# A change to a kernel

A Trainium2 kernel in raw Bass. Each change is traced through the code before it is run; then its result is given, and at the end why.

## The inputs

The reference program's inputs, by name, type and shape:

~~~text
dense_ctx: float32 [1024, 16]
ids: int32 [1024, 39]
tbl_0: float32 [1000, 16]
tbl_1: float32 [125000, 16]
tbl_2: float32 [1000, 16]
tbl_3: float32 [1000, 16]
tbl_4: float32 [1000, 16]
tbl_5: float32 [12500, 16]
tbl_6: float32 [1250, 16]
tbl_7: float32 [1000, 16]
tbl_8: float32 [1000, 16]
tbl_9: float32 [1000, 16]
tbl_10: float32 [1250, 16]
tbl_11: float32 [1000, 16]
tbl_12: float32 [1000, 16]
tbl_13: float32 [1000, 16]
tbl_14: float32 [12500, 16]
tbl_15: float32 [1000, 16]
tbl_16: float32 [125000, 16]
tbl_17: float32 [12500, 16]
tbl_18: float32 [1250, 16]
tbl_19: float32 [1000, 16]
tbl_20: float32 [1250, 16]
tbl_21: float32 [1250, 16]
tbl_22: float32 [12500, 16]
tbl_23: float32 [12500, 16]
tbl_24: float32 [12500, 16]
tbl_25: float32 [12500, 16]
tbl_26: float32 [12500, 16]
tbl_27: float32 [125000, 16]
tbl_28: float32 [1000, 16]
tbl_29: float32 [1000, 16]
tbl_30: float32 [1250, 16]
tbl_31: float32 [12500, 16]
tbl_32: float32 [1250, 16]
tbl_33: float32 [1000, 16]
tbl_34: float32 [12500, 16]
tbl_35: float32 [1000, 16]
tbl_36: float32 [1000, 16]
tbl_37: float32 [12500, 16]
tbl_38: float32 [125000, 16]
W_top1: float32 [400, 512]
b_top1: float32 [512]
W_top2: float32 [512, 256]
b_top2: float32 [256]
W_top3: float32 [256, 1]
L0_rec_W0: float32 [128, 1521]
L0_rec_b0: float32 [128]
L0_rec_W1: float32 [128, 4992]
L0_rec_b1: float32 [128]
L0_rec_W2: float32 [128, 4992]
L0_rec_b2: float32 [128]
~~~

## The kernel

This version passes the check below. Lines that stand in the diff are not repeated here, as marked.

~~~python
import concourse.bass as bass
from concourse import mybir
from contextlib import ExitStack
B, F, D, H = 1024, 39, 16, 128
BT = 128
T = B // BT
COLS = BT * D
N = 512
Q = COLS // N
JJ, KK = 8, 16
NG = (F + JJ - 1) // JJ
NM = H // KK
ND = 3
NT0 = (F // 2 + 1 + ND - 1) // ND
P0 = ND * F
# ... lines 16 to 25 stand in the diff
NP = GROUPS // 2
NX = (F * D + 127) // 128
# ... lines 28 to 44 stand in the diff
    AX = mybir.AxisListType
    x0_rows = nc.dram_tensor("x0_rows", [T, ROWS, COLS], fp32)
    x1_rows = nc.dram_tensor("x1_rows", [T, Q, H, N], fp32)
    ctx = ExitStack()
    with ctx:
        def sb(name, shape, dt=fp32):
            return ctx.enter_context(nc.sbuf_tensor(name, shape, dt))
        def pb(name, shape):
# ... lines 53 to 63 stand in the diff
        eye = sb("eye", [128, 128])
# ... lines 65 to 86 stand in the diff
        x2_ps = pb("x2_ps", [H, 2, N])
        x2_turn_ps = pb("x2_turn_ps", [128, N])
        x0_turn_ps = pb("x0_turn_ps", [128, N])
        g_ps = pb("g_ps", [128, 2, N])
        mlp_ps = pb("mlp_ps", [128, N])
        weights_loaded = sem("weights_loaded")
# ... lines 93 to 98 stand in the diff
        emb_gathered = sem("emb_gathered")
        emb_turned = sem("emb_turned")
        x0_kept = sem("x0_kept")
        x0_stored = sem("x0_stored")
        x0_cols_loaded = sem("x0_cols_loaded")
# ... lines 104 to 111 stand in the diff
        x1_stored = [sem(f"x1_stored{s}") for s in range(2)]
        x1_summed = sem("x1_summed")
        z1_made = sem("z1_made")
        pair_turned = sem("pair_turned")
        x2_turned_kept = sem("x2_turned_kept")
        diag_made = sem("diag_made")
        g_made = sem("g_made")
        g_kept = sem("g_kept")
        z3_made = sem("z3_made")
        z3_kept = sem("z3_kept")
        h1_made = sem("h1_made")
        h1_kept = sem("h1_kept")
        h2_made = sem("h2_made")
        h2_kept = sem("h2_kept")
# ... lines 126 to 132 stand in the diff
            def load_l0(t, q):
                cols = slice(q * N, (q + 1) * N)
                for delta in range(ND):
                    rows = slice(F * delta, F * (delta + 1))
                    sp.dma_start(l0_left[rows, :].unsqueeze(1),
                                 x0_rows[bass.ds(t, 1), 0:F, cols].rearrange("o f n -> f o n")).then_inc(l0_loaded, 16)
# ... lines 139 to 158 stand in the diff
                full, rest = wrap * D // 128, wrap * D % 128
                for rows, g0, ng, at in ((128, 0, NX - 1, 0), (XLAST, NX - 1, 1, 0),
                                         (128, 0, full, F), (rest, full, 1, F)):
                    dst = x0_rows[bass.ds(t, 1), at:at + 1, 0:BT]
                    sp.dma_start(
# ... lines 164 to 208 stand in the diff
            tile(T - 1, last=True)
            sp.wait_ge(y_kept, T)
            sp.dma_start(y_out[:, (T - 1) * BT:], y_sb[:, :]).then_inc(y_stored, 16)
            sp.wait_ge(y_stored, 16 * T)
        @block.gpsimd
        def _(pool):
            nc.gpsimd.memset(eye[:, :], 0.0).then_inc(eye_made, 1)
            pool.wait_ge(eye_made, 1)
            nc.gpsimd.affine_select(out=eye[:, :], in_=eye[:, :], compare_op=ALU.not_equal, fill=1.0, base=0,
                                    pattern=[[-1, 128]], channel_multiplier=1).then_inc(eye_made, 1)
            def gather(row, arrived, semaphore):
                pool.dma_start(ids_sb[:, :], ids[bass.ds(row, BT), :]).then_inc(semaphore, 16)
                pool.wait_ge(eye_made, 2)
                pool.wait_ge(semaphore, arrived)
                for f in range(F):
                    pool.indirect_dma_start(
                        out=emb[:, f, :], out_offset=None, in_=tables[f],
                        in_offset=bass.IndirectOffsetOnAxis(ap=ids_sb[:, f:f + 1], axis=0),
                    ).then_inc(emb_gathered, 16)
            gather(0, 16, first_ids_loaded)
            with pool.Fori(16, 16 * (T - 1) + 1, 16) as t16:
                pool.wait_ge(emb_turned, t16 // 16)
                gather(t16 * (BT // 16), t16, ids_loaded)
        @block.scalar
        def _(act):
            def keep_x0(t):
                act.wait_ge(emb_turned, t + 1)
                if not isinstance(t, int) or t > 0:
                    act.wait_ge(x0_stored, 64 * t)
                nc.scalar.activation(x0_turned[:, 0:NX - 1, :], g_ps[:, 0, :].rearrange("p (g b) -> p g b", b=BT), ACT.Copy)
                nc.scalar.activation(x0_turned[0:XLAST, NX - 1, :], g_ps[0:XLAST, 1, 0:BT], ACT.Copy).then_inc(x0_kept, 1)
            def keep_x1(t, q, used, early=False):
                act.wait_ge(products_used, used)
                if not early:
                    act.wait_ge(x1_stored[q % 2], 16 * (2 * t + q // 2))
                    act.wait_ge(x1_summed, Q * t + q - 1)
                nc.scalar.activation(x1[:, q % 2, :], x1_ps[:, :], ACT.Identity, bias=bias[:, 0:1]).then_inc(x1_kept, 1)
            def keep_x2(t, q, last=False):
                act.wait_ge(products_used, items_made(t, q * CI + CI - 1, last))
                nc.scalar.activation(x2[:, q * N:(q + 1) * N], x2_ps[:, q % 2, :], ACT.Identity,
                                     bias=bias[:, 1:2]).then_inc(x2_kept, 1)
            def tail(n, h):
                if 1 <= h <= NP:
                    p = h - 1
                    act.wait_ge(pair_turned, NP * n + p + 1)
                    nc.scalar.activation(x2_turned[:, p % 2, :, :], x2_turn_ps[:, 0:2 * H].rearrange("p (i h) -> p i h", i=2),
                                         ACT.Copy).then_inc(x2_turned_kept, 1)
                if 2 <= h <= NP + 1:
                    p = h - 2
                    act.wait_ge(g_made, NP * n + p + 1)
                    nc.scalar.activation(
                        g_sb[:, :, :].rearrange("k j (b c) -> k c j b", c=GROUPS)[:, 2 * p:2 * p + 2, :, :],
                        g_ps[:, :, 0:FS * SB].rearrange("k i (j b) -> k i j b", b=SB), ACT.Copy).then_inc(g_kept, 1)
                if h == NP + 2:
                    act.wait_ge(z3_made, n + 1)
                    nc.scalar.activation(z3[:, :], mlp_ps[:, 0:BT], ACT.Identity, bias=bias[:, 3:4]).then_inc(z3_kept, 1)
                if h == NP + 3:
                    act.wait_ge(h1_made, n + 1)
                    for m in range(C1):
                        last = nc.scalar.activation(h1[:, m, :], mlp_ps[:, m * BT:(m + 1) * BT], ACT.Relu,
                                                    bias=bias[:, 4 + m:5 + m])
                    last.then_inc(h1_kept, 1)
                if h == NP + 4:
                    act.wait_ge(h2_made, n + 1)
                    for m in range(C2):
                        last = nc.scalar.activation(h2[:, m, :], mlp_ps[:, m * BT:(m + 1) * BT], ACT.Relu,
                                                    bias=bias[:, 4 + C1 + m:5 + C1 + m])
                    last.then_inc(h2_kept, 1)
                if h == NP + 5:
                    act.wait_ge(y_made, n + 1)
# ... lines 279 to 291 stand in the diff
                            keep_x1(t, q + 1, items_made(t, i, last), early=first and q == 0)
                        else:
                            keep_x1(t + 1, 0, items_made(t, i, last))
                    if i % 2 == 1:
                        h = i // 2
                        if h == 0 and not last:
                            keep_x0(t + 1)
                        if not first:
                            tail(t - 1, h)
                        if h == NP + 1:
                            keep_x2(t, 0, last)
                    if i % CI == CI - 1 and q > 0:
                        keep_x2(t, q, last)
            tile(0, first=True)
            with act.Fori(1, T - 1) as t:
                tile(t)
            tile(T - 1, last=True)
            for h in range(1, NP + 6):
                tail(T - 1, h)
# ... lines 311 to 317 stand in the diff
                                    AX.X, ALU.add).then_inc(mask_made, 1)
            dve.wait_ge(mask_made, 1)
# ... lines 320 to 340 stand in the diff
                    dve.wait_ge(pair_turned, NP * n + p + 1)
                    for i in range(2):
                        last = nc.vector.tensor_tensor(
                            x0_diag[:, p % 2, i, 0:F, :],
                            x0_turn_ps[:, i * F:(i + 1) * F].unsqueeze(2).broadcast_to([128, F, SB]),
                            x0_diag[:, p % 2, i, F, :].unsqueeze(1).broadcast_to([128, F, SB]), ALU.mult)
                    last.then_inc(diag_made, 1)
            def sum_x1(t, q):
                dve.wait_ge(x1_kept, Q * t + q + 1)
                nc.vector.tensor_reduce(z1_parts[:, q, :], x1[:, q % 2, :].rearrange("h (d b) -> h b d", b=BT),
                                        AX.X, ALU.add).then_inc(x1_summed, 1)
            def sum_z1(t):
                dve.wait_ge(x1_summed, Q * t + Q)
                if not isinstance(t, int) or t > 0:
# ... lines 355 to 392 stand in the diff
        def _(pe):
            mm = nc.tensor.matmul
            def turn_emb(t):
                pe.wait_ge(emb_gathered, 16 * F * (t + 1))
                flat = emb[:, :, :].rearrange("b f d -> b (f d)")
                for g in range(NX):
                    rows = XLAST if g == NX - 1 else 128
# ... lines 400 to 426 stand in the diff
                    if p == 0:
                        pe.wait_ge(x2_kept, Q * (n + 1))
                        pe.wait_ge(x0_cols_loaded, 16 * (n + 1))
                    else:
                        pe.wait_ge(x2_turned_kept, NP * n + p)
                        pe.wait_ge(diag_made, NP * n + p)
                    for i in range(2):
                        nc.tensor.transpose(x2_turn_ps[:, i * H:(i + 1) * H], x2[:, 2 * p + i::GROUPS], eye[:, :])
                    for i in range(2):
                        last = nc.tensor.transpose(x0_turn_ps[:, i * F:(i + 1) * F],
                                                   x0_cols[:, 2 * p + i::GROUPS], eye[0:F, 0:F])
                    last.then_inc(pair_turned, 1)
                if 2 <= h <= NP + 1:
                    p = h - 2
                    pe.wait_ge(x2_turned_kept, NP * n + p + 1)
                    pe.wait_ge(diag_made, NP * n + p + 1)
                    if p > 0:
                        pe.wait_ge(g_kept, NP * n + p)
                    for i in range(2):
                        last = mm(g_ps[:, i, 0:FS * SB], x2_turned[:, p % 2, i, :],
                                  x0_diag[:, p % 2, i, :, :].rearrange("p j b -> p (j b)"), start=True, stop=True)
                    last.then_inc(g_made, 1)
                if h == NP + 2:
                    pe.wait_ge(g_kept, NP * (n + 1))
                    for j in range(F):
                        last = mm(mlp_ps[:, 0:BT], w2_sb[:, j, :], g_sb[:, j, :], start=j == 0, stop=j == F - 1)
                    last.then_inc(z3_made, 1)
                if h == NP + 3:
                    pe.wait_ge(z3_kept, n + 1)
                    pe.wait_ge(z1_made, n + 1)
                    pe.wait_ge(dense_loaded, 16 * (n + 1))
                    for m in range(C1):
                        out = mlp_ps[:, m * BT:(m + 1) * BT]
# ... lines 460 to 466 stand in the diff
                    for m in range(C2):
                        for k in range(C1):
                            last = mm(mlp_ps[:, m * BT:(m + 1) * BT], wt2_sb[:, k, 128 * m:128 * (m + 1)], h1[:, k, :],
                                      start=k == 0, stop=k == C1 - 1)
                    last.then_inc(h2_made, 1)
                if h == NP + 5:
                    pe.wait_ge(h2_kept, n + 1)
                    for k in range(C2):
                        last = mm(mlp_ps[0:1, 0:BT], wt3_sb[:, k:k + 1], h2[:, k, :], start=k == 0, stop=k == C2 - 1)
                    last.then_inc(y_made, 1)
                if h == NP + 6:
# ... lines 478 to 497 stand in the diff
                            turn_emb(t + 1)
                        if h == 1 and not last:
                            pe.wait_ge(x0_kept, t + 2)
                        if not first:
                            tail(t - 1, h)
            tile(0, first=True)
            with pe.Fori(1, T - 1) as t:
                tile(t)
            tile(T - 1, last=True)
            for h in range(1, NP + 6):
                tail(T - 1, h)
def kernel(**inputs):
    import numpy as np
    import concourse.bacc as bacc
    from concourse.bass_utils import run_bass_kernel_spmd
    W0 = np.asarray(inputs["L0_rec_W0"]).reshape(H, F, F)
    W1 = np.asarray(inputs["L0_rec_W1"]).reshape(H, F, H)
    W2 = np.asarray(inputs["L0_rec_W2"]).reshape(H, F, H)
    Wt1 = np.asarray(inputs["W_top1"])
    Wt2 = np.asarray(inputs["W_top2"])
    j = np.arange(F)[None, :, None]
    delta = np.arange(NT0)[None, None, :] * ND + np.arange(ND)[:, None, None]
    k = (j + delta) % F
    j = np.broadcast_to(j, k.shape)
    w0a = np.zeros((ND, F, NT0, H), W0.dtype)
    w0b = np.zeros((ND, F, NT0, H), W0.dtype)
    once = np.broadcast_to(delta <= F // 2, k.shape)
    both = once & np.broadcast_to(delta > 0, k.shape)
    w0a[once] = W0[:, j[once], k[once]].T
# ... lines 527 to 540 stand in the diff
        "wt1": Wt1[:3 * H].reshape(3, H, M1).transpose(1, 0, 2),
        "wt1d": Wt1[3 * H:],
        "bt1": np.asarray(inputs["b_top1"]).reshape(C1, 128).T,
        "wt2": Wt2.reshape(C1, 128, M2).transpose(1, 0, 2),
        "bt2": np.asarray(inputs["b_top2"]).reshape(C2, 128).T,
        "wt3": np.asarray(inputs["W_top3"]).reshape(C2, 128).T,
    }
    for f in range(F):
        arrays[f"tbl_{f}"] = np.asarray(inputs[f"tbl_{f}"])
    nc = bacc.Bacc("TRN2", target_bir_lowering=False, num_devices=1)
    aps = {}
    for name in arrays:
        arrays[name] = np.ascontiguousarray(arrays[name])
        aps[name] = nc.dram_tensor(f"in_{name}", arrays[name].shape, mybir.dt.from_np(arrays[name].dtype),
# ... lines 555 to 560 stand in the diff
~~~

## The check

Each version is built for the chip and then run in the instruction-level simulator with its race detector on. The run must end, and the outputs must be finite and agree with the reference within bounds. A version can fail by a data race, a semaphore race, a deadlock, NaN or inf, wrong values, a read of memory that it has not written, or a refusal by the build. The simulator fills memory that was never written with NaN and refuses most reads of bytes that still belong to an earlier tile.

## Change 1, to the kernel above

~~~diff
--- before.py
+++ after.py
@@ -16,10 +16,13 @@
 ROWS = F + ND * NT0 - 1
 HALF = 4
 RING = 3
+SPLIT = 2
 CI = 2 * (NG + 1)
 ITEMS = Q * CI
-L0_ITEM = 2
-LEAD = 2
+L0_ITEMS = 2
+LG = (3, 2)
+LEAD = L0_ITEMS
+FIRST = (-CI, -CI + 1)
 FS = F + 1
 SB = BT // D
 GROUPS = BT // SB
@@ -28,17 +31,34 @@
 XLAST = F * D - 128 * (NX - 1)
 M1, M2 = 512, 256
 C1, C2 = M1 // 128, M2 // 128
-def hook_item(h):
-    return 2 * h + 1
 def items_made(t, i, last=False):
-    gone = 2 if last and i >= ITEMS - CI + L0_ITEM + 2 else 0
+    if isinstance(t, int) and t == 0 and i < 0:
+        return i - FIRST[0] + 1
+    gone = L0_ITEMS if last and i >= ITEMS - CI + L0_ITEMS else 0
     return LEAD + ITEMS * t + i + 1 - gone
 def is_l0(i):
-    return i % CI in (L0_ITEM, L0_ITEM + 1)
+    return i % CI < L0_ITEMS
 def skipped(i, last):
     return last and i >= ITEMS - CI and is_l0(i)
-def build(nc, ids, tables, dense_t, w0a, w0b, b0, w1, b1, w2, b2, wt1, wt1d, bt1, wt2, bt2, wt3, y_out):
+def slot_free(t, i, slots, last=False):
+    if isinstance(t, int) and t == 0 and i < slots:
+        return i + 1 if 0 <= i < LEAD else None
+    back = i - slots
+    while skipped(back, last):
+        back -= slots
+    return items_made(t, back, last)
+def before(t, i, last):
+    if isinstance(t, int) and t == 0 and i == 0:
+        return FIRST[-1]
+    return i - 1 - L0_ITEMS if skipped(i - 1, last) else i - 1
+def tiles_of(i):
+    n = NT0 - HALF if i % CI == 1 else HALF
+    return n, n - SPLIT
+def l1_item(i):
+    return divmod(i % CI - L0_ITEMS, NG)
+def build(nc, ids, tables, dense_t, w0a, w0b, b0, w1, w1s, b1, w2, b2, wt1, wt1d, bt1, wt2, bt2, wt3, y_out):
     fp32 = mybir.dt.float32
+    fp32r = mybir.dt.float32r
     i32 = mybir.dt.int32
     ALU = mybir.AluOpType
     ACT = mybir.ActivationFunctionType
@@ -53,11 +73,14 @@
             return ctx.enter_context(nc.psum_tensor(name, shape, fp32))
         def sem(name):
             return ctx.enter_context(nc.semaphore(name))
-        w0_sb = sb("w0_sb", [P0, NT0, H])
-        w1_sb = sb("w1_sb", [128, NG * NM, H])
+        w0_sb = sb("w0_sb", [P0, NT0 - 2 * SPLIT, H])
+        w0_hi = sb("w0_hi", [P0, 2 * SPLIT, H], fp32r)
+        w0_lo = sb("w0_lo", [P0, 2 * SPLIT, H], fp32r)
+        w1_sb = sb("w1_sb", [128, 2 * NG * (HALF - SPLIT), H])
+        w1_hi = sb("w1_hi", [128, 2 * NG * SPLIT, H], fp32r)
+        w1_lo = sb("w1_lo", [128, 2 * NG * SPLIT, H], fp32r)
         w2_sb = sb("w2_sb", [H, F, H])
         wt1_sb = sb("wt1_sb", [H, 3, M1])
-        wt1d_sb = sb("wt1d_sb", [D, M1])
         wt2_sb = sb("wt2_sb", [128, C1, M2])
         wt3_sb = sb("wt3_sb", [128, C2])
         bias = sb("bias", [128, 4 + C1 + C2])
@@ -65,22 +88,23 @@
         ids_sb = sb("ids_sb", [BT, F], i32)
         emb = sb("emb", [BT, F, D])
         x0_turned = sb("x0_turned", [128, NX, BT])
-        x0_cols = sb("x0_cols", [F, COLS])
+        shared = sb("shared", [128, COLS])
         x2 = sb("x2", [H, COLS])
         g_sb = sb("g_sb", [H, FS, BT])
         z1_parts = sb("z1_parts", [H, Q, BT])
         z1 = sb("z1", [H, BT])
         z3 = sb("z3", [H, BT])
-        dense_sb = sb("dense_sb", [D, BT])
         h1 = sb("h1", [128, C1, BT])
         h2 = sb("h2", [128, C2, BT])
         y_sb = sb("y_sb", [1, BT])
         l0_left = sb("l0_left", [P0, N])
         l0_right = sb("l0_right", [P0, NT0, N])
-        l1_left = sb("l1_left", [128, 2, NG, N])
-        l1_right = sb("l1_right", [128, 2, NM, N])
+        l1_left = sb("l1_left", [128, NG, N])
+        l1_right = sb("l1_right", [128, NM, N])
         x1 = sb("x1", [H, 2, N])
         products = sb("products", [128, RING, HALF, N])
+        products_hi = sb("products_hi", [128, 2, SPLIT, N], fp32r)
+        products_lo = sb("products_lo", [128, 2, SPLIT, N], fp32r)
         x2_turned = sb("x2_turned", [128, 2, 2, H])
         x0_diag = sb("x0_diag", [128, 2, 2, FS, SB])
         x1_ps = pb("x1_ps", [H, N])
@@ -93,6 +117,8 @@
         eye_made = sem("eye_made")
         mask_made = sem("mask_made")
         w0_folded = sem("w0_folded")
+        w_hi_made = sem("w_hi_made")
+        w_lo_made = sem("w_lo_made")
         b2_scaled = sem("b2_scaled")
         first_ids_loaded = sem("first_ids_loaded")
         ids_loaded = sem("ids_loaded")
@@ -104,8 +130,11 @@
         dense_loaded = sem("dense_loaded")
         l0_loaded = sem("l0_loaded")
         left_loaded = [sem(f"left_loaded{s}") for s in range(2)]
+        w1s_loaded = sem("w1s_loaded")
         right_loaded = [sem(f"right_loaded{s}") for s in range(2)]
         products_made = sem("products_made")
+        hi_made = sem("hi_made")
+        lo_made = sem("lo_made")
         products_used = sem("products_used")
         x1_kept = sem("x1_kept")
         x2_kept = sem("x2_kept")
@@ -126,7 +155,12 @@
         y_made = sem("y_made")
         y_kept = sem("y_kept")
         y_stored = sem("y_stored")
-        w0b_sb = x2[0:P0, 0:NT0 * H].rearrange("p (t h) -> p t h", t=NT0)
+        x0_cols = shared[0:F, :]
+        wt1d_sb = shared[64:64 + D, 0:M1]
+        dense_sb = shared[64:64 + D, M1:M1 + BT]
+        w0a_sb = x2[0:P0, 0:NT0 * H].rearrange("p (t h) -> p t h", t=NT0)
+        w0b_sb = x2[0:P0, NT0 * H:2 * NT0 * H].rearrange("p (t h) -> p t h", t=NT0)
+        w1s_sb = l1_right[:, :, :].rearrange("p m n -> p (m n)")[:, 0:2 * NG * SPLIT * H].rearrange("p (t h) -> p t h", h=H)
         block = ctx.enter_context(nc.Block())
         @block.sync
         def _(sp):
@@ -139,20 +173,23 @@
                     src = x0_rows[bass.ds(t, 1), delta:delta + 1, cols]
                     sp.dma_start(l0_right[rows, :, :],
                                  bass.AP(x0_rows, src.offset, [[COLS, F], [ND * COLS, NT0], [1, N]])).then_inc(l0_loaded, 16)
-            def load_left(t, q):
+            def load_left(t, q, part):
+                g0, ng = part * LG[0], LG[part]
                 for jj in range(JJ):
-                    src = x0_rows[bass.ds(t, 1), jj:jj + 1, q * N:(q + 1) * N]
-                    sp.dma_start(l1_left[KK * jj:KK * (jj + 1), q % 2, :, :],
-                                 bass.AP(x0_rows, src.offset, [[0, KK], [JJ * COLS, NG], [1, N]])
-                                 ).then_inc(left_loaded[q % 2], 16)
-            def load_right(t, q, stored):
-                s = q % 2
-                sp.dma_start(x1_rows[bass.ds(t, 1), q, :, :].rearrange("o h n -> h o n"), x1[:, s, :].unsqueeze(1)).then_inc(x1_stored[s], 16)
-                sp.wait_ge(x1_stored[s], stored)
+                    row = JJ * g0 + jj
+                    src = x0_rows[bass.ds(t, 1), row:row + 1, q * N:(q + 1) * N]
+                    sp.dma_start(l1_left[KK * jj:KK * (jj + 1), g0:g0 + ng, :],
+                                 bass.AP(x0_rows, src.offset, [[0, KK], [JJ * COLS, ng], [1, N]])
+                                 ).then_inc(left_loaded[part], 16)
+            def store_x1(t, q):
+                sp.dma_start(x1_rows[bass.ds(t, 1), q, :, :].rearrange("o h n -> h o n"),
+                             x1[:, q % 2, :].unsqueeze(1)).then_inc(x1_stored[q % 2], 16)
+            def load_right(t, q, half):
+                maps = slice(HALF * KK * half, HALF * KK * (half + 1))
                 for jj in range(JJ):
-                    sp.dma_start(l1_right[KK * jj:KK * (jj + 1), s, :, :],
-                                 x1_rows[bass.ds(t, 1), q, :, :].rearrange("o (m k) n -> (o k) m n", k=KK)
-                                 ).then_inc(right_loaded[s], 16)
+                    sp.dma_start(l1_right[KK * jj:KK * (jj + 1), HALF * half:HALF * (half + 1), :],
+                                 x1_rows[bass.ds(t, 1), q, maps, :].rearrange("o (m k) n -> (o k) m n", k=KK)
+                                 ).then_inc(right_loaded[half], 16)
             def store_x0(t):
                 sp.wait_ge(x0_kept, t + 1)
                 wrap = ROWS - F
@@ -164,45 +201,55 @@
                         bass.AP(x0_rows, dst.offset + g0 * 128 * BT, [[BT, rows], [128 * BT, ng], [1, BT]]),
                         x0_turned[0:rows, g0:g0 + ng, :],
                     ).then_inc(x0_stored, 16)
-            for dst, src in ((w0_sb[:, :, :], w0a), (w0b_sb, w0b), (bias[:, 0:1], b0), (bias[:, 1:2], b1),
+            sp.dma_start(w1s_sb, w1s).then_inc(w1s_loaded, 16)
+            for dst, src in ((w0a_sb, w0a), (w0b_sb, w0b), (bias[:, 0:1], b0), (bias[:, 1:2], b1),
                              (bias[:, 2:3], b2), (bias[:, 4:4 + C1], bt1), (bias[:, 4 + C1:4 + C1 + C2], bt2),
                              (w1_sb[:, :, :], w1), (w2_sb[:, :, :], w2), (wt1_sb[:, :, :], wt1),
-                             (wt1d_sb[:, :], wt1d), (wt2_sb[:, :, :], wt2), (wt3_sb[:, :], wt3)):
+                             (wt1d_sb, wt1d), (wt2_sb[:, :, :], wt2), (wt3_sb[:, :], wt3)):
                 sp.dma_start(dst, src).then_inc(weights_loaded, 16)
             store_x0(0)
             sp.wait_ge(x0_stored, 64)
             load_l0(0, 0)
-            load_left(0, 0)
+            for part in range(2):
+                load_left(0, 0, part)
             sp.wait_ge(products_made, LEAD)
             load_l0(0, 1)
             sp.wait_ge(x1_kept, 1)
-            load_right(0, 0, 16)
+            store_x1(0, 0)
+            sp.wait_ge(x1_stored[0], 16)
+            sp.wait_ge(w_lo_made, 2)
+            for half in range(2):
+                load_right(0, 0, half)
             def tile(t, first=False, last=False):
                 for q in range(Q):
                     i = q * CI
                     nt, nq = (t, q + 1) if q + 1 < Q else (t + 1, 0)
+                    nnt, nnq = (t, q + 2) if q + 2 < Q else (t + 1, q + 2 - Q)
+                    if not (last and q + 2 >= Q):
+                        sp.wait_ge(products_made, items_made(t, i + L0_ITEMS - 1))
+                        load_l0(nnt, nnq)
                     if not (last and q == Q - 1):
-                        if not (first and q == 0):
-                            sp.wait_ge(products_made, items_made(t, i - 1))
-                        load_left(nt, nq)
-                        nnt, nnq = (t, q + 2) if q + 2 < Q else (t + 1, q + 2 - Q)
-                        if not (last and q + 2 >= Q):
-                            sp.wait_ge(products_made, items_made(t, i + L0_ITEM + 1))
-                            load_l0(nnt, nnq)
                         sp.wait_ge(x1_kept, Q * t + q + 2)
                         if q == 2 and not first:
                             sp.wait_ge(h1_made, t)
-                        load_right(nt, nq, 16 * (2 * nt + nq // 2 + 1))
+                        store_x1(nt, nq)
                     if q == 0 and not last:
                         store_x0(t + 1)
                     if q == 2:
-                        sp.dma_start(x0_cols[:, :].unsqueeze(1),
-                                     x0_rows[bass.ds(t, 1), 0:F, :].rearrange("o f n -> f o n")
+                        sp.dma_start(x0_cols.unsqueeze(1), x0_rows[bass.ds(t, 1), 0:F, :].rearrange("o f n -> f o n")
                                      ).then_inc(x0_cols_loaded, 16)
-                        sp.dma_start(dense_sb[:, :], dense_t[:, bass.ds(t * BT, BT)]).then_inc(dense_loaded, 16)
+                        sp.dma_start(dense_sb, dense_t[:, bass.ds(t * BT, BT)]).then_inc(dense_loaded, 16)
                     if q == 3 and not first:
                         sp.wait_ge(y_kept, t)
                         sp.dma_start(y_out[:, bass.ds((t - 1) * BT, BT)], y_sb[:, :]).then_inc(y_stored, 16)
+                    if not (last and q == Q - 1):
+                        sp.wait_ge(hi_made, items_made(t, i + L0_ITEMS + NG - 1))
+                        load_right(nt, nq, 0)
+                        sp.wait_ge(products_made, items_made(t, i + L0_ITEMS + NG + LG[0] - 1))
+                        load_left(nt, nq, 0)
+                        sp.wait_ge(products_made, items_made(t, i + CI - 1))
+                        load_left(nt, nq, 1)
+                        load_right(nt, nq, 1)
             tile(0, first=True)
             with sp.Fori(1, T - 1) as t:
                 tile(t)
@@ -279,13 +326,37 @@
                     nc.scalar.activation(y_sb[:, :], mlp_ps[0:1, 0:BT], ACT.Copy).then_inc(y_kept, 1)
                 if h == ITEMS // 2 - 1:
                     act.wait_ge(y_stored, 16 * (n + 1))
+            def split_item(t, i, last=False):
+                n, whole = tiles_of(i)
+                rows = P0 if is_l0(i) else 128
+                act.wait_ge(products_made, items_made(t, i, last))
+                free = slot_free(t, i, 2, last)
+                if free is not None:
+                    act.wait_ge(products_used, free)
+                nc.scalar.activation(products_hi[0:rows, i % 2, :, :], products[0:rows, i % RING, whole:n, :],
+                                     ACT.Copy).then_inc(hi_made, 1)
             act.wait_ge(b2_scaled, 1)
+            act.wait_ge(w0_folded, 3)
+            nc.scalar.activation(w0_hi[:, 0:SPLIT, :], w0a_sb[:, HALF - SPLIT:HALF, :], ACT.Copy)
+            nc.scalar.activation(w0_hi[:, SPLIT:, :], w0a_sb[:, NT0 - SPLIT:, :], ACT.Copy).then_inc(w_hi_made, 1)
+            act.wait_ge(w1s_loaded, 16)
+            nc.scalar.activation(w1_hi[:, :, :], w1s_sb, ACT.Copy).then_inc(w_hi_made, 1)
             keep_x0(0)
+            for i in (*FIRST, 0, 1):
+                split_item(0, i)
             keep_x1(0, 0, LEAD, early=True)
             def tile(t, first=False, last=False):
                 for i in range(ITEMS):
                     q = i // CI
-                    if i % CI == L0_ITEM + 1 and not skipped(i, last):
+                    if i % CI == L0_ITEMS + NG - 3 and not (last and q == Q - 1):
+                        nt, nq = (t, q + 1) if q + 1 < Q else (t + 1, 0)
+                        act.wait_ge(x1_stored[nq % 2], 16 * (2 * nt + nq // 2 + 1))
+                    if i + 2 >= ITEMS:
+                        if not last:
+                            split_item(t + 1, i + 2 - ITEMS)
+                    elif not skipped(i + 2, last):
+                        split_item(t, i + 2, last)
+                    if i % CI == L0_ITEMS - 1 and not skipped(i, last):
                         if q + 1 < Q:
                             if q == 1 and not last:
                                 act.wait_ge(x0_stored, 64 * (t + 2))
@@ -311,7 +382,13 @@
         @block.vector
         def _(dve):
             dve.wait_ge(weights_loaded, 16 * 13)
-            nc.vector.tensor_tensor(w0_sb[:, :, :], w0_sb[:, :, :], w0b_sb, ALU.add).then_inc(w0_folded, 1)
+            dve.wait_ge(w1s_loaded, 16)
+            whole = HALF - SPLIT
+            nc.vector.tensor_tensor(w0_sb[:, 0:whole, :], w0a_sb[:, 0:whole, :], w0b_sb[:, 0:whole, :], ALU.add).then_inc(w0_folded, 1)
+            nc.vector.tensor_tensor(w0_sb[:, whole:, :], w0a_sb[:, HALF:NT0 - SPLIT, :], w0b_sb[:, HALF:NT0 - SPLIT, :],
+                                    ALU.add).then_inc(w0_folded, 1)
+            dve.wait_ge(w0_folded, 2)
+            nc.vector.tensor_tensor(w0a_sb, w0a_sb, w0b_sb, ALU.add).then_inc(w0_folded, 1)
             nc.vector.tensor_scalar(bias[:, 3:4], bias[:, 2:3], float(D), None, ALU.mult).then_inc(b2_scaled, 1)
             dve.wait_ge(eye_made, 2)
             nc.vector.tensor_reduce(x0_diag[:, 0, 0, F, :], eye[:, :].rearrange("p (d b) -> p b d", b=SB),
@@ -320,21 +397,40 @@
             for s, i in ((0, 1), (1, 0), (1, 1)):
                 nc.vector.tensor_copy(x0_diag[:, s, i, F, :], x0_diag[:, 0, 0, F, :]).then_inc(mask_made, 1)
             dve.wait_ge(mask_made, 4)
-            def multiply_l0(t, q, half, slot):
-                c = Q * t + q
-                n = min(HALF, NT0 - HALF * half)
-                if half == 0:
-                    dve.wait_ge(l0_loaded, 16 * 2 * ND * (c + 1))
-                nc.vector.tensor_tensor(products[0:P0, slot, 0:n, :],
-                                        l0_left[:, :].unsqueeze(1).broadcast_to([P0, n, N]),
-                                        l0_right[:, HALF * half:HALF * half + n, :], ALU.mult).then_inc(products_made, 1)
-            def multiply_l1(t, q, g, half, slot):
-                if g == 0 and half == 0:
-                    dve.wait_ge(left_loaded[q % 2], 16 * JJ * (2 * t + q // 2 + 1))
-                    dve.wait_ge(right_loaded[q % 2], 16 * JJ * (2 * t + q // 2 + 1))
-                nc.vector.tensor_tensor(products[:, slot, :, :],
-                                        l1_left[:, q % 2, g, :].unsqueeze(1).broadcast_to([128, HALF, N]),
-                                        l1_right[:, q % 2, HALF * half:HALF * (half + 1), :], ALU.mult).then_inc(products_made, 1)
+            dve.wait_ge(w_hi_made, 1)
+            nc.vector.tensor_tensor(w0_lo[:, 0:SPLIT, :], w0a_sb[:, HALF - SPLIT:HALF, :], w0_hi[:, 0:SPLIT, :].bitcast(fp32), ALU.subtract)
+            nc.vector.tensor_tensor(w0_lo[:, SPLIT:, :], w0a_sb[:, NT0 - SPLIT:, :], w0_hi[:, SPLIT:, :].bitcast(fp32),
+                                    ALU.subtract).then_inc(w_lo_made, 1)
+            dve.wait_ge(w_hi_made, 2)
+            nc.vector.tensor_tensor(w1_lo[:, :, :], w1s_sb, w1_hi[:, :, :].bitcast(fp32), ALU.subtract).then_inc(w_lo_made, 1)
+            def multiply(t, i):
+                q, n = i // CI, tiles_of(i)[0]
+                slot = i % RING
+                if is_l0(i):
+                    at = HALF * (i % CI)
+                    if i % CI == 0:
+                        dve.wait_ge(l0_loaded, 16 * 2 * ND * (Q * t + q + 2))
+                    left, right = l0_left[:, :], l0_right[:, at:at + n, :]
+                    out = products[0:P0, slot, 0:n, :]
+                else:
+                    half, g = l1_item(i)
+                    arrived = 16 * JJ * (Q * t + q + 1)
+                    if half == 0 and g == 0:
+                        dve.wait_ge(left_loaded[0], arrived)
+                    if half == 0 and g == LG[0]:
+                        dve.wait_ge(left_loaded[1], arrived)
+                    if g == 0:
+                        dve.wait_ge(right_loaded[half], arrived)
+                    left, right = l1_left[:, g, :], l1_right[:, HALF * half:HALF * (half + 1), :]
+                    out = products[:, slot, :, :]
+                nc.vector.tensor_tensor(out, left.unsqueeze(1).broadcast_to([left.shape[0], n, N]), right,
+                                        ALU.mult).then_inc(products_made, 1)
+            def split_item(t, i, last=False):
+                n, whole = tiles_of(i)
+                rows = P0 if is_l0(i) else 128
+                dve.wait_ge(hi_made, items_made(t, i, last))
+                nc.vector.tensor_tensor(products_lo[0:rows, i % 2, :, :], products[0:rows, i % RING, whole:n, :],
+                                        products_hi[0:rows, i % 2, :, :].bitcast(fp32), ALU.subtract).then_inc(lo_made, 1)
             def tail(n, h):
                 if 1 <= h <= NP:
                     p = h - 1
@@ -355,38 +451,34 @@
                     dve.wait_ge(h1_made, t)
                 nc.vector.tensor_reduce(z1[:, :], z1_parts[:, :, :].rearrange("h q b -> h b q"),
                                         AX.X, ALU.add).then_inc(z1_made, 1)
-            multiply_l0(0, 0, 0, -2 % RING)
-            multiply_l0(0, 0, 1, -1 % RING)
+            for i in FIRST:
+                multiply(0, i)
+            split_item(0, FIRST[0])
             def tile(t, first=False, last=False):
                 for i in range(ITEMS):
                     q, r = i // CI, i % CI
                     if not skipped(i, last):
-                        back = i - RING
-                        if skipped(back, last):
-                            back -= RING
-                        if not (first and i < RING - LEAD):
-                            dve.wait_ge(products_used, items_made(t, back, last))
-                        if is_l0(i):
-                            nt, nq = (t, q + 1) if q + 1 < Q else (t + 1, 0)
-                            multiply_l0(nt, nq, r - L0_ITEM, i % RING)
-                        else:
-                            g = 0 if r < L0_ITEM else (r - L0_ITEM) // 2
-                            multiply_l1(t, q, g, r % 2, i % RING)
-                    if i % 2 == 1 and not first:
+                        free = slot_free(t, i, RING, last)
+                        if free is not None:
+                            dve.wait_ge(products_used, free)
+                        multiply(t, i)
+                        split_item(t, before(t, i, last), last)
+                    if i % 2 == 0 and not first:
                         tail(t - 1, (i - RING) // 2)
                     if first and i == 1:
                         sum_x1(0, 0)
-                    if r == L0_ITEM + 1 + RING + 1 and not (last and q == Q - 1):
+                    if r == L0_ITEMS + RING and not (last and q == Q - 1):
                         if q + 1 < Q:
                             sum_x1(t, q + 1)
                         else:
                             sum_x1(t + 1, 0)
-                    if q == Q - 2 and r == CI - 2:
+                    if q == Q - 2 and r == L0_ITEMS + RING + 2:
                         sum_z1(t)
             tile(0, first=True)
             with dve.Fori(1, T - 1) as t:
                 tile(t)
             tile(T - 1, last=True)
+            split_item(T - 1, ITEMS - 1, last=True)
             for h in range(1, NP + 1):
                 tail(T - 1, h)
         @block.tensor
@@ -400,27 +492,35 @@
                     last = nc.tensor.transpose(g_ps[0:rows, g // 4, (g % 4) * BT:(g % 4 + 1) * BT],
                                                flat[:, 128 * g:128 * g + rows], eye[:, :])
                 last.then_inc(emb_turned, 1)
-            def layer0(t, q, half, slot, made):
-                c = Q * t + q
+            def contract(out, w, w_hi, w_lo, at, at_split, rows, i, made, first, last):
+                n, whole = tiles_of(i)
+                for k in range(whole):
+                    mm(out, w[:, at + k, :], products[0:rows, i % RING, k, :], start=first and k == 0, stop=False)
+                pe.wait_ge(lo_made, made)
+                for k in range(SPLIT):
+                    hi = products_hi[0:rows, i % 2, k, :]
+                    mm(out, w_hi[:, at_split + k, :], hi, start=False, stop=False)
+                    mm(out, w_hi[:, at_split + k, :], products_lo[0:rows, i % 2, k, :], start=False, stop=False)
+                    end = mm(out, w_lo[:, at_split + k, :], hi, start=False, stop=last and k == SPLIT - 1)
+                end.then_inc(products_used, 1)
+            def layer0(t, i, made):
+                c = Q * t + i // CI + 1
+                half = i % CI
                 pe.wait_ge(products_made, made)
                 if half == 0 and not (isinstance(c, int) and c < 1):
                     pe.wait_ge(x1_kept, c)
-                n = min(HALF, NT0 - HALF * half)
-                for k in range(n):
-                    at = HALF * half + k
-                    last = mm(x1_ps[:, :], w0_sb[:, at, :], products[0:P0, slot, k, :],
-                              start=at == 0, stop=at == NT0 - 1)
-                last.then_inc(products_used, 1)
-            def layer1(t, q, g, half, slot, made):
+                contract(x1_ps[:, :], w0_sb, w0_hi, w0_lo, (HALF - SPLIT) * half, SPLIT * half, P0, i, made,
+                         half == 0, half == 1)
+            def layer1(t, i, made):
+                q = i // CI
                 c = Q * t + q
+                half, g = l1_item(i)
                 pe.wait_ge(products_made, made)
                 if g == 0 and half == 0 and not (isinstance(c, int) and c < 2):
                     pe.wait_ge(x2_kept, c - 1)
-                for k in range(HALF):
-                    at = NM * g + HALF * half + k
-                    last = mm(x2_ps[:, q % 2, :], w1_sb[:, at, :], products[:, slot, k, :],
-                              start=at == 0, stop=at == NG * NM - 1)
-                last.then_inc(products_used, 1)
+                at = NG * half + g
+                contract(x2_ps[:, q % 2, :], w1_sb, w1_hi, w1_lo, (HALF - SPLIT) * at, SPLIT * at, 128, i, made,
+                         at == 0, at == 2 * NG - 1)
             def tail(n, h):
                 if 1 <= h <= NP:
                     p = h - 1
@@ -460,7 +560,7 @@
                         cols = slice(128 * m, 128 * (m + 1))
                         for k, z in enumerate((z1[:, :], g_sb[:, F, :], z3[:, :])):
                             mm(out, wt1_sb[:, k, cols], z, start=k == 0, stop=False)
-                        last = mm(out, wt1d_sb[:, cols], dense_sb[:, :], start=False, stop=True)
+                        last = mm(out, wt1d_sb[:, cols], dense_sb, start=False, stop=True)
                     last.then_inc(h1_made, 1)
                 if h == NP + 4:
                     pe.wait_ge(h1_kept, n + 1)
@@ -478,20 +578,13 @@
                     pe.wait_ge(y_kept, n + 1)
             pe.wait_ge(eye_made, 2)
             turn_emb(0)
-            pe.wait_ge(w0_folded, 1)
-            layer0(0, 0, 0, -2 % RING, 1)
-            layer0(0, 0, 1, -1 % RING, 2)
+            pe.wait_ge(w_lo_made, 2)
+            for i in FIRST:
+                layer0(0, i, items_made(0, i))
             def tile(t, first=False, last=False):
                 for i in range(ITEMS):
-                    q, r = i // CI, i % CI
-                    made = items_made(t, i, last)
                     if not skipped(i, last):
-                        if is_l0(i):
-                            nt, nq = (t, q + 1) if q + 1 < Q else (t + 1, 0)
-                            layer0(nt, nq, r - L0_ITEM, i % RING, made)
-                        else:
-                            g = 0 if r < L0_ITEM else (r - L0_ITEM) // 2
-                            layer1(t, q, g, r % 2, i % RING, made)
+                        (layer0 if is_l0(i) else layer1)(t, i, items_made(t, i, last))
                     if i % 2 == 1:
                         h = i // 2
                         if h == 0 and not last:
@@ -527,14 +620,16 @@
     w0b[both] = W0[:, k[both], j[both]].T
     w1 = np.zeros((H, NG * JJ, H), W1.dtype)
     w1[:, :F] = W1
-    w1 = w1.reshape(H, NG, JJ, NM, KK).transpose(2, 4, 1, 3, 0).reshape(128, NG * NM, H)
+    w1 = w1.reshape(H, NG, JJ, 2, HALF, KK).transpose(2, 5, 3, 1, 4, 0)
+    whole = HALF - SPLIT
     arrays = {
         "ids": np.asarray(inputs["ids"]),
         "dense_t": np.asarray(inputs["dense_ctx"]).T,
         "w0a": w0a.reshape(P0, NT0, H),
         "w0b": w0b.reshape(P0, NT0, H),
         "b0": np.asarray(inputs["L0_rec_b0"]).reshape(H, 1),
-        "w1": w1,
+        "w1": w1[..., :whole, :].reshape(128, -1, H),
+        "w1s": w1[..., whole:, :].reshape(128, -1, H),
         "b1": np.asarray(inputs["L0_rec_b1"]).reshape(H, 1),
         "w2": W2.transpose(2, 1, 0),
         "b2": np.asarray(inputs["L0_rec_b2"]).reshape(H, 1),
@@ -555,6 +650,6 @@
                                    kind="ExternalInput").ap()
     y_out = nc.dram_tensor("out_y", (1, B), mybir.dt.float32, kind="ExternalOutput").ap()
     build(nc, aps["ids"], [aps[f"tbl_{f}"] for f in range(F)], *[aps[n] for n in (
-        "dense_t", "w0a", "w0b", "b0", "w1", "b1", "w2", "b2", "wt1", "wt1d", "bt1", "wt2", "bt2", "wt3")], y_out)
+        "dense_t", "w0a", "w0b", "b0", "w1", "w1s", "b1", "w2", "b2", "wt1", "wt1d", "bt1", "wt2", "bt2", "wt3")], y_out)
     r = run_bass_kernel_spmd(nc, [{f"in_{name}": a for name, a in arrays.items()}], core_ids=[0])
     return r.results[0]["out_y"].reshape(B, 1)
~~~

### Trace

1. The diff, hunk by hunk.
- Constants: `SPLIT = 2`, L0 items move to r = 0, 1 of each 12-item chunk, `LG = (3, 2)`, `FIRST = (-12, -11)`.
- Helpers `items_made`, `slot_free`, `before`, `tiles_of`, `l1_item`.
- SBUF: `w0_hi/lo`, `w1_hi/lo`, `products_hi/lo` in fp32r; `l1_left/right` become single; `shared` holds x0_cols, wt1d, dense; `w0a_sb`, `w0b_sb` sit in x2, `w1s_sb` in l1_right.
- Semaphores `w_hi_made`, `w_lo_made`, `w1s_loaded`, `hi_made`, `lo_made`; left/right semaphores are now per part/half.
- SP: loads split and moved; the wait on `x1_stored` goes to the scalar queue.
- ACT and DVE gain `split_item`; DVE tail moves to even items; PE gets `contract`.
- Host: w1 is reordered and cut into w1, w1s.

2. Space, in bytes per partition. NT0 = 7, P0 = 117, NG = 5, NP = 8.
- Weights: w0 1536 + 2048 + 2048, w1 3 × 10240, w2 19968, wt1 6144, wt2 4096, wt3 8, bias 40: 66608.
- eye 512, ids 156, emb 2496, x0_turned 2560, shared 8192, x2 8192, g_sb 20480: 109196.
- z1_parts, z1, z3 3072, h1 and h2 3072, y 512: 115852.
- l0 2048 + 14336, l1 10240 + 16384, x1 4096: 162956.
- products 24576, hi and lo 16384, x2_turned 2048, x0_diag 5120: 211084.

The Trainium skill's SBUF page gives about 208 KiB usable, 212992. About 1900 bytes remain, so small padding still fits.

3. Aliases. w0a takes x2 columns 0:896 and w0b 896:1792 of 2048. w1s takes 20 × 128 = 2560 of l1_right's 4096. Who overwrites them? `keep_x2` waits on `products_used`, and PE starts items only after `pe.wait_ge(w_lo_made, 2)`; the first `load_right` follows `sp.wait_ge(w_lo_made, 2)`. All reads of w0a, w0b and w1s precede that count. In `shared`, x0_cols uses partitions 0:39, wt1d and dense 64:80, disjoint. Both matmul operands start at 64, a legal row tile.

4. Weight preparation. w0_sb takes tiles 0, 1 and 4 before `dve.wait_ge(w0_folded, 2)`, then w0a is folded in place (count 3). ACT waits 3 and writes hi from tiles 2, 3 and 5, 6; DVE waits `w_hi_made` 1 for w0_lo and 2 for w1_lo. `w0_sb[:, 2]` is `w0a_sb[:, 4:5]`, matching `at` = 2, `whole` = 1 for the second L0 item. The list awaited by `16 * 13` has 13 entries; w1s has its own semaphore. ACT needs count 3 before DVE waits on it, so there is no cycle.

5. Is fp32r legal? Hi is written by ACT Copy into fp32r, lo by DVE subtraction into fp32r, and every fp32r matmul pairs two fp32r operands. DVE reads hi through `.bitcast(fp32)`. All tensor inputs start at partition 0. PSUM output stays fp32, 512 columns, one bank. The Trainium skill does not say that fp32 and fp32r matmuls may not share a group. Numerically whole tiles stay fp32, and hi·hi + hi·lo + lo·hi drops only lo·lo.

6. Accumulation flags. L0 starts at half 0, k = 0 and stops at half 1, split k = 1. L1 starts at `at` = 0 and stops at `at` = 9. Host order (JJ, KK, 2, NG, HALF, H) gives index (NG·half + g)·2 + k, the index PE forms.

7. Start-up by hand. FIRST items have slots 0, 1 and counts 1, 2; item 0 has slot 0, count 3, and waits products_used 1; item 1 waits 2; item 2 takes slot 2 unawaited; item 3 waits `items_made(0, 0)` = 3. DVE order is F0, F1, lo F0, item 0, lo F1, item 1, lo 0, sum_x1. Can item 1's wait for used 2 stall? lo F1 needs hi 2, and ACT makes F0, F1 hi without a slot wait. ACT then splits 0 and 1, needing used 1 and 2, both reachable, and then runs `keep_x1(0, 0)`, which lets `sum_x1(0, 0)` and SP's first store proceed. l0_loaded thresholds 96 and 192 match the first two loads; `load_l0(0, 1)` follows products_made 2.

8. Middle buffers. Multiply i overwrites a products slot after PE used i−3; PE had `pe.wait_ge(lo_made, made)`, so ACT's and DVE's reads are also past. ACT's hi write waits used i−2. DVE's lo write has no such wait itself; does it race with PE? `dve.wait_ge(hi_made, …)` inherits ACT's used i−2, which closes it. At a tile start `before` gives −1: slots 2 and 1 equal 47 % 3 and 47 % 2, and the count 2 + 48t equals item 47 of the previous tile.

9. Last tile. Items 36, 37 vanish. Item 38 waits on 35 for three slots and 34 for two; 39 on 33 and 35; 40 on 34 and 38. Parities and residues agree. `gone` = 2 from item 38, `before(38)` = 35. Item 47's lo comes from the explicit final split.

10. SP single buffers. `load_l0` of chunk c+2 follows both L0 products of c+1. `load_left` part 0 follows r = 9 (half 1, g = 2); part 1 and right half 1 follow r = 11. Right half 0 follows hi_made of r = 6, so its last multiply is finished. But does anything order `load_right` after `store_x1`'s DRAM write? ACT at r = 4 does `act.wait_ge(x1_stored[nq % 2], …)` immediately before `split_item` of r = 6, and `sp.wait_ge(hi_made, items_made(t, i + 6))` needs that split. This supplies the completion wait the DMA page demands. The counts 16·(2nt + nq//2 + 1) match stores per parity, and the next same-parity store is later than this wait.

11. Cross-tile DRAM reads. store_x0(t+1) is issued at q = 0. ACT waits x0_stored 64(t+2) at q = 1 before keep_x1 of chunk 2; SP waits that x1_kept before q = 2 loads L0 of t+1. Left loads come later still.

12. Deadlock through tails. DVE tail p now runs after item 2p+6, while PE needs its diag after item 2p+5. DVE item 2p+6 needs used 2p+3 and hi 2p+5. ACT makes that hi at iteration 2p+3 before its tail there, needing only used 2p+3 and products 2p+5. PE has already issued the first and DVE the second. PE's transpose of p waits diag p−1, after DVE item 2p+4; that needs used 2p+1 and hi 2p+3, also available. At r = 1, ACT's split r = 3 needs used r = 1, which precedes PE's tail. sum_x1 at r = 5 follows keep_x1 at ACT r = 1. SP's wait for h1_made at q = 2 needs PE's tail at item 23, before ACT's x1_stored wait at item 28. Each chain ends.

13. Remaining counts: left and right semaphores reach 128(c+1) per chunk, as `arrived`; a following load starts only after DVE consumed the previous one. sum_z1 at q = 2, r = 7 follows sum_x1 of chunk 3 at r = 5. y's store still precedes ACT's wait at h = 23. DVE's x0_diag slot guard is `dve.wait_ge(pair_turned, NP * n + p + 1)`.

14. No fault was found. The riskiest new access is right half 0 reading x1_rows without a direct store wait; the ACT wait at r = 4 carried by `hi_made` closes it. Residual doubt lies in the tight space and fp32r acceptance. The forecast is a pass.

Verdict before the run: it passes the check (chance of passing: 80 in 100).

### Result

The version deadlocked.

~~~text
DeadlockException: Deadlock detected!
simulate(): machine quiescent with 18 timeline(s) still parked — deadlock:
  Core 0: PE waits for DVE, DVE waits for PE.
  The program has branches, so an instruction said to be still to come may never run.
  Core 0: PE is stuck at I-4856 (Matmult, kernel.py:502): lo_made (Sem123) is 373 and must be >= 374. DVE I-2962 (TensorTensor, kernel.py:432) would add 1, but comes 2 instructions after I-2959, where DVE is stuck; 10 more instructions would add to it.
  Core 0: DVE is stuck at I-2959 (EventSemaphore, just before kernel.py:426): products_used (Sem124) is 373 and must be >= 374. PE I-4861 (Matmult, kernel.py:504) would add 1, but comes 5 instructions
~~~

## Trying a fix

PE waits for `lo_made` 374 at 373; DVE waits for `products_used` 374 at 373. The message is cut after PE's "comes 5 instructions". With t = 7, `items_made` gives 2 + 336 + i + 1, so 374 is item 35 of the last tile. Items 36 and 37 are skipped, so `slot_free` sends item 38 back to item 35. The changed loop waits there for `products_used` 374, and only after `multiply(t, i)` calls `split_item(t, before(t, i, last), last)`, whose item is also 35. PE cannot release 35 without that lo, so the two wait in a ring. A repair can put 35's lo before item 38's wait. Every other slot owner is at least two made items back, its lo already issued, so only the resume point needs the reversed order; elsewhere the overlap stays.

~~~diff
--- before.py
+++ after.py
@@ -459,9 +459,13 @@
                     q, r = i // CI, i % CI
                     if not skipped(i, last):
+                        resumed = skipped(i - 1, last)
+                        if resumed:
+                            split_item(t, before(t, i, last), last)
                         free = slot_free(t, i, RING, last)
                         if free is not None:
                             dve.wait_ge(products_used, free)
                         multiply(t, i)
-                        split_item(t, before(t, i, last), last)
+                        if not resumed:
+                            split_item(t, before(t, i, last), last)
                     if i % 2 == 0 and not first:
                         tail(t - 1, (i - RING) // 2)
~~~

ACT splits item 35 at its iteration 33, needing only item 33 used, so DVE can make lo 374, PE can finish 35, and item 38 gets its slot. Each lo is still made once and in order, so no count or space total moves. ACT's hi of 38 follows `keep_x2` of chunk 2, which PE then satisfies; for three slots, DVE's items 39 and 40 look back to 33 and 34. A fault in the closing tails, never reached before, remains the main risk. Chance of passing: 88 in 100.

The patched version passed the check.

The run confirms that the ring is gone and that nothing behind it fails the check; the patched version was not run on a chip. The patch cures the fault and gives up no overlap, since item 38's multiply had to await item 35's release anyway. The forecast's "needing only item 33 used" is false: ACT's `split_item` first waits `products_made` for item 35, which DVE has already made.

## Why change 1 failed

The rule: an engine may not wait for a release that depends on an instruction it has still to issue. It comes from the code and the message. The Trainium skill calls VectorE's queue strict FIFO and lists unsatisfiable semaphore waits as a cause of hangs, so a chip would hang as well (not run). Before the change, DVE owed PE nothing more for an item's matmuls once it had signalled that item's `products_made`.

The trace in hindsight. Step 9 missed the ring with every needed fact in hand: "Item 38 waits on 35 for three slots" and "`before(38)` = 35". It checked residues and the offset of 2, but took correct counts for progress, and never placed the two facts in DVE's program order.

Step 12 then wrote "Each chain ends" after tracing only the regular item rhythm and the tails, where DVE waits on i − 3 and owes split i − 1. It did not try the skip. Step 7 made the ordered DVE list for the start-up; the same list for items 35 and 38 would have shown the cycle. Step 14's forecast of a pass falls with these.

In the kernel before the change the skipped items were 38 and 39, and the matching slot wait, of item 40 on item 37, was harmless: for item 37 PE's `layer1` waited only for `products_made`, with no later DVE instruction owed.

To carry over. When a change delays one engine's second stage for item i until after the next item's slot wait, list that engine's instructions across every skipped item, and check that no wait it passes before an owed second stage depends on that stage, directly or through another engine.
